# A change to a kernel

A Trainium2 kernel in raw Bass. Each change is traced through the code before it is run; then its result is given, and at the end why.

## The inputs

The reference program's inputs, by name, type and shape:

~~~text
x: float32 [16, 64, 256]
ctx_2048: float32 [16, 64, 256]
L0_xattn_wq: float32 [256, 256]
L0_xattn_bq: float32 [256]
L0_xattn_wkv: float32 [512, 256]
L0_xattn_bkv: float32 [512]
L0_xattn_wp: float32 [256, 256]
L0_xattn_bp: float32 [256]
L0_ffn_gate_weight: float32 [8, 256]
L0_ffn_gate_w: float32 [8, 176, 256]
L0_ffn_up_w: float32 [8, 176, 256]
L0_ffn_down_w: float32 [8, 256, 176]
L0_ffn_sh_gate_w: float32 [352, 256]
L0_ffn_sh_up_w: float32 [352, 256]
L0_ffn_sh_down_w: float32 [256, 352]
L1_xattn_Wq: float32 [256, 2048]
L1_xattn_Wk: float32 [256, 2048]
L1_xattn_Wv: float32 [256, 2048]
L1_xattn_Wo: float32 [2048, 256]
L1_ffn_W: float32 [256, 256]
L1_ffn_b: float32 [256]
L1_ffn_lora_A: float32 [8, 16, 256]
L1_ffn_lora_B: float32 [8, 256, 16]
L1_ffn_gate_w: float32 [8, 256]
L1_ffn_gate_b: float32 [8]
L2_xattn_Wh: float32 [2, 128, 128]
L2_xattn_wg_w: float32 [256, 256]
L2_xattn_wo_w: float32 [256, 256]
L2_xattn_gn_gamma: float32 [256]
L2_xattn_gn_beta: float32 [256]
L2_ffn_Wg: float32 [256, 8]
L2_ffn_W1: float32 [8, 256, 704]
L2_ffn_W3: float32 [8, 256, 704]
L2_ffn_W2: float32 [8, 704, 256]
L3_ffn_W_q: float32 [256, 128]
L3_ffn_keys: float32 [2, 64, 64]
L3_ffn_down_embed: float32 [512, 256]
L3_ffn_up_embed: float32 [512, 256]
L3_ffn_gate_w: float32 [256, 1024]
L3_ffn_up_w: float32 [256, 1024]
L3_ffn_down_w: float32 [1024, 256]
~~~

## The kernel

This version passes the check below. Parts that the changes do not touch are left out, as marked.

~~~python
import itertools
from contextlib import ExitStack, contextmanager
import concourse.bass as bass
import numpy as np
from concourse import mybir
F32 = mybir.dt.float32
I32 = mybir.dt.int32
U32 = mybir.dt.uint32
ALU = mybir.AluOpType
ACT = mybir.ActivationFunctionType
AX = mybir.AxisListType
P = 128
T = 1024
D = 256
KB = D // P
NT = T // P
SEQ = 64
SEQS = T // SEQ
LOADED = 16
# ... lines 20 to 23 left out
EXPERTS = 8
TILES = 2 * T // P + EXPERTS - 1
# ... lines 26 to 29 left out
class Chain:
    def __init__(self, eng, sem, passed):
        self.eng, self.sem, self.passed, self.base, self.n = eng, sem, passed, 0, 0
    def step(self, ins):
        ins.then_inc(self.sem, 1)
        self.n += 1
        self.eng.wait_ge(self.sem, self.base + self.n)
    def mark(self, ins):
        ins.then_inc(self.sem, 1)
        self.n += 1
    def wait(self):
        self.eng.wait_ge(self.sem, self.base + self.n)
# ... lines 42 to 53 left out
        self.base, self.n = start + trips * per, 0
class Core:
    def __init__(self, nc, ctx, dram):
        self.nc, self.ctx, self.dram = nc, ctx, dram
# ... lines 58 to 60 left out
    def sb(self, name, shape, dt=F32):
        return self.ctx.enter_context(self.nc.sbuf_tensor(name, shape, dt))
# ... lines 63 to 79 left out
    def take(self, *dims, dt=F32, rows=P):
        n = int(np.prod(dims))
        assert self.at + n <= self.width, (self.at, n, self.width)
        ap = self.buf[0:rows, self.at:self.at + n]
        self.at += n
        if dt != F32:
            ap = ap.bitcast(dt)
        if len(dims) > 1:
            names = "abcde"[:len(dims)]
            ap = ap.rearrange(f"p ({' '.join(names)}) -> p {' '.join(names)}",
                              **{c: d for c, d in zip(names[1:], dims[1:])})
        return ap
def bc(ap, axis, n):
    shape = list(ap.shape)
    return ap.unsqueeze(axis).broadcast_to(shape[:axis] + [n] + shape[axis:])
def shared(nc, ctx, dram):
    k = Core(nc, ctx, dram)
    k.X = k.sb("X", [P, NT, D])
    k.CTXT = k.sb("CTXT", [P, KB, T])
    k.XNT = k.sb("XNT", [P, KB, T])
    k.xs = [k.sb(f"xs{p}", [P, D]) for p in (0, 1)]
    k.xT = [k.sb(f"xT{p}", [P, KB, P]) for p in (0, 1)]
    k.st = [k.sb(f"st{p}", [P, 6]) for p in (0, 1)]
    k.mv = [k.sb(f"mv{p}", [P, 2]) for p in (0, 1)]
    k.ve = [k.sb(f"ve{p}", [P, 1]) for p in (0, 1)]
    k.rstd = [k.sb(f"rstd{p}", [P, 1]) for p in (0, 1)]
    k.ident = k.sb("ident", [P, P])
    k.ones = k.sb("ones", [P, P])
    k.tri = k.sb("tri", [P, P])
# ... lines 109 to 115 stand in the diff
    k.strip1 = k.sb("strip1", [P, 4])
    k.col8 = k.sb("col8", [P, 4, 32])
    k.strips = k.sb("strips", [P, 2, 4, 4])
    k.strip_ok = k.sem("strip_ok")
    k.bank = k.ctx.enter_context(nc.psum_tensor("bank", [P, 8, 512], F32))
    k.big = k.sb("big", [P, 38200])
    k.arena_buf, k.early, k.late = k.big[:, 0:16200], k.big[:, 16200:29400], k.big[:, 29400:38200]
    k.sh_g, k.sh_u, k.sh_d = k.sb("shared_g", [P, KB, 352]), k.sb("shared_u", [P, KB, 352]), k.sb("shared_d", [P, 3, D])
    k.gates = k.sb("gates", [P, 2, KB, EXPERTS])
    k.bias0 = k.sb("bias0", [P, D + 4])
    k.moe, k.moe_at = None, None
    k.x_tile = k.sem("x_tile")
# ... lines 128 to 139 left out
def constants(k):
    def pool(e):
        e.memset(k.ident[:, :], 0.0).then_inc(k.const, 1)
        e.memset(k.ones[:, :], 1.0).then_inc(k.const, 1)
        e.memset(k.tri[:, :], 1.0).then_inc(k.const, 1)
# ... lines 145 to 151 stand in the diff
        e.iota(k.slot_no[:, :], pattern=[[1, TILES]], base=0, channel_multiplier=0,
               allow_small_or_imprecise_dtypes=True).then_inc(k.const, 1)
        e.wait_ge(k.const, 9)
        e.affine_select(out=k.ident[:, :], in_=k.ident[:, :], compare_op=ALU.not_equal, fill=1.0,
                        base=0, pattern=[[-1, P]], channel_multiplier=1).then_inc(k.const, 1)
        e.affine_select(out=k.tri[:, :], in_=k.tri[:, :], compare_op=ALU.is_ge, fill=0.0,
                        base=-1, pattern=[[1, P]], channel_multiplier=-1).then_inc(k.const, 1)
        e.affine_select(out=k.lower[:, :, :], in_=k.lower[:, :, :], compare_op=ALU.is_ge, fill=0.0,
                        base=-1, pattern=[[1, EXPERTS], [-1, EXPERTS]], channel_multiplier=0)\
# ... lines 161 to 166 left out
        e.affine_select(out=k.strips[:, 0], in_=k.strips[:, 0], compare_op=ALU.is_ge, fill=0.0, base=0,
                        pattern=[[-32, 4], [-8, 4]], channel_multiplier=1)
        e.affine_select(out=k.strips[:, 1], in_=k.strips[:, 1], compare_op=ALU.not_equal, fill=1.0, base=0,
                        pattern=[[-32, 4], [-1, 4]], channel_multiplier=1)
        e.affine_select(out=k.col8[:, :, :], in_=k.col8[:, :, :], compare_op=ALU.is_ge, fill=0.0, base=0,
                        pattern=[[-8, 4], [1, 32]], channel_multiplier=0).then_inc(k.strip_ok, 1)
        e.wait_ge(k.strip_ok, 2)
        e.affine_select(out=k.strips[:, 0], in_=k.strips[:, 0], compare_op=ALU.is_ge, fill=0.0, base=7,
                        pattern=[[32, 4], [8, 4]], channel_multiplier=-1)
        e.affine_select(out=k.col8[:, :, :], in_=k.col8[:, :, :], compare_op=ALU.is_ge, fill=0.0, base=7,
                        pattern=[[8, 4], [-1, 32]], channel_multiplier=0).then_inc(k.strip_ok, 1)
# ... lines 178 to 189 left out
    return dict(pool=pool, pe=pe, act=act, dve=dve)
# ... lines 191 to 211 left out
def ln_tiles_dve(e, k, ch, at0, free=None, then=None):
# ... lines 213 to 238 left out
    ch.step(e.tensor_reduce(am, src, AX.X, ALU.max, apply_absolute_value=True))
# ... lines 240 to 249 left out
def attention_qdq(k, l):
    H, HD = 16, 16
    HP, RG, R = H // 2, 4, 32
    at0 = 8 * l
    done0 = LOADED + 8 * l
    A = Arena(k.arena_buf, 16200)
    W = Arena(k.early, 3472)
# ... lines 257 to 268 left out
    mx, ri = [A.take(H) for _ in (0, 1)], [A.take(H) for _ in (0, 1)]
# ... lines 270 to 273 left out
    S = {n: k.sem("a0_" + n) for n in per_tile + ("wq_ld", "wk_ld", "wp_ld", "w_dq", "w_ps", "w_sb", "hd", "p_sb",
                                                 "pt_ps", "pt_sb")}
# ... lines 276 to 281 left out
    def sp(e):
        e.dma_start(wn[0], g["wq"]).then_inc(S["wq_ld"], 16)
        e.dma_start(bqk, g["bqk"]).then_inc(S["wk_ld"], 16)
        e.dma_start(wk, g["wkT"]).then_inc(S["wk_ld"], 16)
        e.dma_start(k.CTXT[:, :, :], g["ctxT"]).then_inc(k.ctx_ld, 16)
        e.dma_start(wv, g["wvT"]).then_inc(S["wk_ld"], 16)
        for dst, src in ((wn[1], g["wp"]), (bv, g["bv"]),
                         (bp, g["bp"].partition_broadcast(P))):
            e.dma_start(dst, src).then_inc(S["wp_ld"], 16)
    def pool(e):
# ... lines 292 to 297 left out
        e.affine_select(out=head, in_=head, compare_op=ALU.is_ge, fill=0.0, base=0,
                        pattern=[[-HD, RG * 2]], channel_multiplier=1).then_inc(k.masks, 1)
        e.wait_ge(k.masks, masks0 + 4)
        e.affine_select(out=head, in_=head, compare_op=ALU.is_ge, fill=0.0, base=HD - 1,
                        pattern=[[HD, RG * 2]], channel_multiplier=-1).then_inc(k.masks, 1)
# ... lines 303 to 306 left out
        for p in (0, 1):
            e.affine_select(out=ones[p], in_=ones[p], compare_op=ALU.is_ge, fill=0.0, base=0,
                            pattern=[[0, H], [-SEQ, 2]], channel_multiplier=1).then_inc(k.masks, 1)
        e.wait_ge(k.masks, masks0 + 9)
        for p in (0, 1):
            e.affine_select(out=ones[p], in_=ones[p], compare_op=ALU.is_ge, fill=0.0, base=SEQ - 1,
                            pattern=[[0, H], [SEQ, 2]], channel_multiplier=-1).then_inc(k.masks, 1)
# ... lines 314 to 334 left out
    def dve(e):
        ch = k.chain(e, "dve")
# ... lines 337 to 343 left out
        def maxima(t):
# ... lines 345 to 349 left out
            e.tensor_tensor(pr[p], s, bc(m, 3, SEQ), ALU.subtract).then_inc(S["d_sb"], 1)
# ... lines 351 to 358 left out
        def result(t):
            e.wait_ge(S["y_ps"], t + 1)
            e.wait_ge(S["x_pre"], t + 1)
            e.tensor_tensor(k.X[:, t, :], k.X[:, t, :], k.bank[:, V, D:2 * D], ALU.add).then_inc(k.x_tile, 1)
# ... lines 363 to 371 left out
        e.tensor_tensor(bkm, bc(odd, 1, KB), bc(bqk[:, 2:4], 2, 2), ALU.mult).then_inc(S["hd"], 1)
        normalise(1)
        e.wait_ge(k.x_tile, done0)
# ... lines 375 to 456 left out
    def pe(e):
# ... lines 458 to 485 left out
        def values(t):
            if t >= 3:
                e.wait_ge(k.x_tile, done0 + t - 2)
# ... lines 489 to 534 left out
        def result(t):
# ... lines 536 to 539 left out
            mm(e, bank[:, V, D:2 * D], [(oT[t % 2][:, kb], wT[1][:, kb]) for kb in range(KB)]).then_inc(S["y_ps"], 1)
# ... lines 541 to 570 left out
    return dict(sp=sp, pool=pool, dve=dve, act=act, pe=pe)
def rank_dve(e, ch, k, mask, s, n, ra, rb):
# ... lines 573 to 575 left out
    ch.mark(e.tensor_tensor(a, bc(s, 2, n), bc(s, 3, n), ALU.is_gt))
    ch.step(e.tensor_tensor(b, bc(s, 2, n), bc(s, 3, n), ALU.is_equal))
    ch.step(e.tensor_tensor(b, b, bc(k.lower[:, 0:n, 0:n], 1, groups), ALU.mult))
    ch.step(e.tensor_tensor(a, a, b, ALU.add))
    ch.step(e.tensor_reduce(mask, a, AX.X, ALU.add))
    ch.step(e.tensor_scalar(mask, mask, 2.0, None, ALU.is_lt))
# ... lines 582 to 588 stand in the diff
    NB = -(-F // row)
    FP = NB * row
    RING, YS = 4, 2
    LAG = 1 if shared_expert else 0
    WGU, WD = KB * 2 * F, NB * D
    STRIDE = WGU + WD
# ... lines 595 to 601 stand in the diff
    A = Arena(k.big[:, low:3384], 3384 - low)
    hot = A.take(2, NT, P)
    slot = A.take(2, NT, TILES)
    LG, EX, W8, MK, PRE, CN = [A.take(NT, E) for _ in range(6)]
    DM = LG
    mxr, smr, rir, sumd = [A.take(NT) for _ in range(4)]
    pos, pt, pr = [A.take(2, NT) for _ in range(3)]
# ... lines 609 to 611 left out
    eidf = A.take(TILES)
    run, invT = [hot[:, 1, 3 + n].rearrange("p (t e) -> p t e", e=E) for n in range(4)], hot[:, 1, 7]
    ra, rb = hot[:, 0, 0:4].rearrange("p t m -> p (t m)"), hot[:, 0, 4:8].rearrange("p t m -> p (t m)")
    eq = hot[:, 1, 0:3].rearrange("p t m -> p (t m)")[:, 0:TILES * E].rearrange("p (s e) -> p s e", e=E)
    A = Arena(k.big[:, low:3384], 3384 - low)
    h1, hh, hT = A.take(F), A.take(FP), A.take(NB, P)
    xgT = [A.take(KB, P) for _ in (0, 1)]
    ys = [A.take(D) for _ in range(YS)]
    if shared_expert:
        A = Arena(k.big[:, 3384:16200], 16200 - 3384)
        XN = A.take(NT, D)
        ring = A.take(2 * RING, D)
        hT = [hT, A.take(NB, P)]
        FS, FB = 352, (128, 128, 96)
        sg, sh = [A.take(512) for _ in (0, 1)], A.take(2, len(FB), 512)
        shg, shu, shd = k.sh_g, k.sh_u, k.sh_d
    else:
# ... lines 629 to 645 stand in the diff
    k.moe_at = {n: start[n] + ends[n] for n in MOE_SEMS}
    TURN, LOGIT, COUNT, INV = 0, 2 + 2 * LAG, 2 + 2 * LAG, 3 + 2 * LAG
    if shared_expert:
        GU, HT, Y, XT = (4, 5), (6, 7), (0, 1), (2, 3)
# ... lines 650 to 652 left out
    def after(e, name, n):
        e.wait_ge(S[name], start[name] + n)
    def tell(ins, name, n=1):
        return ins.then_inc(S[name], n)
    def sp(e):
        if shared_expert:
            for dst, src in ((gw, g[prefix + "_gate"]), (shg[:, :, :], g["sh_g"]), (shu[:, :, :], g["sh_u"]),
                             (shd[:, 0:2], g["sh_d"][0:256].rearrange("(b p) d -> p b d", p=P)),
                             (shd[0:96, 2], g["sh_d"][256:352])):
                tell(e.dma_start(dst, src), "gate_ld", 16)
        else:
            tell(e.dma_start(gw, g[prefix + "_gate"]), "gate_ld", 16)
        order = [(x, 0) for x in range(E)] if shared_expert else \
            [(x, d) for d, group in ((2, (3, 4)), (3, (1, 2, 5)), (5, (0, 6, 7))) for x in group]
        for x, d in order:
            if d:
                e.wait_ge(k.x_tile, LOADED + 8 * min(d, l))
            w = WB[:, x * STRIDE:(x + 1) * STRIDE]
            tell(e.dma_start(w[:, 0:WGU], g[prefix + "_gu"][x].rearrange("p k f -> p (k f)")), "wts", 16)
            tell(e.dma_start(w[0:row, WGU:STRIDE].rearrange("p (b d) -> p b d", d=D),
# ... lines 673 to 679 stand in the diff
        if shared_expert:
            for n in range(6):
# ... lines 682 to 702 stand in the diff
            ln_stats_dve(e, k, ch, t, t)
        for n in range(4):
            ch.mark(e.memset(run[n][:, 0:NT], 0.0))
            ch.mark(e.memset(sums[n][:, 0:E], 0.0))
        for t in range(NT):
            p = t % 2
            e.wait_ge(k.ln_rstd, at0 + t + 1)
            e.tensor_scalar(XN[:, t], k.X[:, t, :], k.mv[p][:, 0:1], k.rstd[p][:, 0:1], ALU.subtract, ALU.mult)\
# ... lines 711 to 714 left out
        after(e, "lg_ps", NT)
        ch.step(e.tensor_reduce(mxr, lg, AX.X, ALU.max))
        tell(e.tensor_tensor(LG, lg, bc(mxr, 2, E), ALU.subtract), "mx")
        after(e, "ex", 1)
        ch.step(e.tensor_reduce(smr, EX, AX.X, ALU.add))
        ch.step(e.reciprocal(rir, smr))
        ch.step(e.tensor_tensor(EX, EX, bc(rir, 2, E), ALU.mult))
# ... lines 722 to 727 left out
        tell(e.tensor_tensor(W8, EX, MK, ALU.mult), "mk")
        after(e, "mk", 1)
        if not shared_expert:
            ch.step(e.tensor_reduce(smr, W8, AX.X, ALU.add))
            ch.step(e.reciprocal(rir, smr))
            ch.step(e.tensor_tensor(W8, W8, bc(rir, 2, E), ALU.mult))
        after(e, "cnt", 1)
        ch.mark(e.tensor_copy(PRE, k.bank[:, COUNT, 0:NT * E].rearrange("p (t e) -> p t e", e=E)))
# ... lines 736 to 741 left out
        for n, d in enumerate((1, 2, 4)):
            if n == 0:
                ch.mark(e.tensor_tensor(PRE, PRE, OFF, ALU.add))
            ch.step(e.tensor_tensor(sums[n + 1][:, E:2 * E], sums[n][:, E:2 * E], sums[n][:, E - d:2 * E - d], ALU.add))
        bend, before_it = sums[3][:, E:2 * E], sums[3][:, E - 1:2 * E - 1]
        ch.step(e.tensor_scalar(bx, before_it, float(P), 1.0, ALU.mult, ALU.add))
        ch.step(e.tensor_tensor(PRE, PRE, bc(bx, 1, NT), ALU.add))
        ch.step(e.tensor_tensor(DM, PRE, MK, ALU.mult))
# ... lines 750 to 761 stand in the diff
        tell(e.tensor_copy(invT[0:TILES], k.bank[0:TILES, INV, 0:P]), "inv_sb")
        after(e, "inv_t", 1)
        tell(e.tensor_copy(inv, k.bank[:, INV, P:P + TILES]), "inv")
        for d, w in ((pos[:, 0], wA), (pos[:, 1], wB)):
            ch.step(e.tensor_tensor(CN, DM, bc(d, 2, E), ALU.is_equal))
            ch.step(e.tensor_tensor(CN, CN, W8, ALU.mult))
            ch.step(e.tensor_reduce(w, CN, AX.X, ALU.add))
        ch.step(e.tensor_tensor(eq, bc(bend, 1, TILES), bc(k.slot_no[:, :], 2, E), ALU.is_le))
        ch.step(e.tensor_reduce(eidf, eq, AX.X, ALU.add))
        tell(e.tensor_scalar(eid, eidf, E - 1.0, float(STRIDE), ALU.min, ALU.mult), "eid")
# ... lines 772 to 774 left out
        if shared_expert:
            for t in range(NT):
                after(e, "shy_ps", t + 1)
                tell(e.tensor_tensor(k.X[:, t, :], k.X[:, t, :], k.bank[:, SHY[t % 2], 0:D], ALU.add), "shy")
        def product(s):
# ... lines 780 to 788 left out
            tell(ins, "h_sb")
        def turned(s):
            after(e, "ht_ps", s + 1)
            tell(e.tensor_copy(hT[s % 2][:, 4:NB], k.bank[:, HT[0] + 1, 0:(NB - 4) * P]
                               .rearrange("p (b m) -> p b m", m=P)), "ht_dve")
        def result(s):
            after(e, "y_ps", s + 1)
            if s >= YS:
                after(e, f"y_st{s % YS}", 16 * (s // YS))
            tell(e.tensor_copy(ys[s % YS], k.bank[:, Y[s % 2], 0:D]), "y_sb")
        for s in range(TILES):
            product(s)
            if s >= 1 + LAG:
                result(s - 1 - LAG)
            if NB > 4:
                turned(s)
# ... lines 805 to 814 stand in the diff
            e.wait_ge(k.xt_ps, at0 + t + 1 + CREDIT)
            dst = k.XNT[:, :, t * P:(t + 1) * P] if shared_expert else k.xT[t % 2][:, :, :]
            if not shared_expert and t >= 2:
                after(e, "lg_ps", t - 1)
            e.copy(dst, k.bank[:, TURN + t % 2, 0:D].rearrange("p (k m) -> p k m", k=KB)).then_inc(k.xt_sb, 1)
        def shared(n):
            after(e, "sh_ps", n + 1)
            if n >= 2:
                after(e, "sh_h", n - 1)
            m, b = FB[n % 3], SHB[n % 2]
            tell(e.activation(sg[n % 2][0:m], k.bank[0:m, b, :], ACT.Silu), "sh_s")
            tell(e.copy(sh[0:m, n // 3, n % 3], k.bank[0:m, b + 1, :]), "sh_u")
        after(e, "mx", 1)
        tell(e.activation(EX, LG, ACT.Exp), "ex")
        if shared_expert:
            for n in range(6):
                shared(n)
        def rows(s):
# ... lines 833 to 835 left out
            tell(e.copy(xgT[s % 2], k.bank[:, XT[s % 2], 0:D].rearrange("p (k m) -> p k m", k=KB)), "xgt_sb")
        def gate(s):
# ... lines 838 to 840 left out
            src = k.bank[:, GU[s % 2], 0:F] if shared_expert else k.bank[:, 0:NC, 0:chunk]
            dst = h1 if shared_expert else h1.rearrange("p (n c) -> p n c", n=NC)
            tell(e.activation(dst, src, ACT.Silu), "hs")
        def turned(s):
            after(e, "ht_ps", s + 1)
            if s >= 1 + LAG:
                after(e, "y_ps", s - LAG)
# ... lines 848 to 856 stand in the diff
            if s < TILES:
                gate(s)
            if s + 1 < TILES and not LAG:
                rows(s + 1)
            if s >= LAG:
# ... lines 862 to 871 stand in the diff
            if n >= 2 and b == 0:
                after(e, "sh_u", n - 1)
            w, c = (shg, shu)[b], n % 3
            ins = mm(e, bank[0:FB[c], SHB[n % 2] + b, :],
                     [(w[:, kb, c * P:c * P + FB[c]], k.XNT[:, kb, n // 3 * 512:(n // 3 + 1) * 512]) for kb in range(KB)])
            if b == 1:
                tell(ins, "sh_ps")
        def shared_down(t):
            if t == 0:
                after(e, "sh_h", 3)
            if t == 4:
                after(e, "sh_h", 6)
            if t >= 2:
                after(e, "shy", t - 1)
            tell(mm(e, bank[:, SHY[t % 2], 0:D],
                    [(sh[0:n, t // 4, b, t % 4 * P:(t % 4 + 1) * P], shd[0:n, b]) for b, n in enumerate(FB)]), "shy_ps")
# ... lines 888 to 964 left out
        def down(s):
            after(e, "ht_act", s + 1)
            if NB > 4:
                after(e, "ht_dve", s + 1)
            if s >= 1 + LAG:
                after(e, "y_sb", s - LAG)
            for b in range(NB):
                ins = e.matmul(bank[:, Y[s % 2], 0:D], hT[s % 2][0:row, b, :],
                               WB[0:row, bass.ds(at[s] + (WGU + b * D), D)], start=b == 0, stop=b == NB - 1)
            tell(ins, "y_ps")
        place(0)
        turn(0)
        for s in range(TILES + 1 + LAG):
            if s < TILES:
                gate_up(s)
            if LAG and 1 <= s <= TILES:
                turn_h(s - 1)
            if not LAG and s >= 1:
                down(s - 1)
            if s + 1 < TILES:
                turn(s + 1)
            if not LAG and s < TILES:
# ... lines 987 to 993 stand in the diff
    FIRST = 4
    at0, done0 = 8 * l, LOADED + 8 * l
    A = Arena(k.arena_buf, 16200)
    W, W2 = Arena(k.late, 2048), Arena(k.late[:, 6900:8800], 1900)
    w3 = [a.take(3, KB, HD) for a in (W, W, W2, W2)]
    wo = [W.take(D) for _ in (0, 1)]
    qT = [A.take(T) for _ in (0, 1)]
# ... lines 1001 to 1003 left out
    cT = A.take(T)
    mx, sm, ri = A.take(NT), A.take(NT), A.take(NT)
    assert A.at <= 8000
    A = Arena(k.big[:, 8000:16200], 8200)
    kT = [A.take(T) for _ in range(FIRST)]
    v = [A.take(NT, HD) for _ in range(FIRST)]
    S = {n: k.sem("a2_" + n) for n in
         ("w0", "w1", "w2", "w3", "o0", "o1", "f_ps", "f_sb", "s_ps", "d_sb", "p_sb", "pb", "qk_ps", "qk_sb", "v_ps", "v_sb", "pt_ps",
          "pt_act", "pt_dve", "wo_ps", "wo_sb", "c_ps", "c_sb")}
    wsem, osem = [S["w0"], S["w1"], S["w2"], S["w3"]], [S["o0"], S["o1"]]
    g = k.dram
    masks0 = k.count_masks(1)
# ... lines 1016 to 1041 stand in the diff
            ln_rstd_pool(e, k, at0 + t, t % 2)
    def dve(e):
        ch = k.chain(e, "dve")
        e.sem_inc(S["wo_sb"], 2)
# ... lines 1046 to 1052 left out
        def v_copy(h):
            if h < FIRST:
                return
            e.wait_ge(S["v_ps"], h - FIRST + 1)
            e.tensor_copy(v[h % FIRST], k.bank[:, VB:VB + 2, :].rearrange("p b (t d) -> p (b t) d", d=HD))\
                .then_inc(S["v_sb"], 1)
        def softmax(h):
# ... lines 1060 to 1062 left out
            e.tensor_tensor(s_sb, s, bc(mx, 2, SEQ), ALU.subtract).then_inc(S["d_sb"], 1)
# ... lines 1064 to 1067 left out
            e.tensor_tensor(pb[64:128, :, 1], s_sb[64:128], bc(ri[64:128], 2, SEQ), ALU.mult).then_inc(S["pb"], 1)
# ... lines 1069 to 1086 left out
        for j in range(4):
            e.wait_ge(S["wo_ps"], (H - 1) * 4 + (j + 1))
            for t in (2 * j, 2 * j + 1):
                e.tensor_tensor(k.X[:, t], k.X[:, t], k.bank[:, QK0 + j % 2, (t % 2) * D:(t % 2 + 1) * D],
                                ALU.add).then_inc(k.x_tile, 1)
    def act_first(e):
# ... lines 1093 to 1132 left out
    def pe_first(e):
        for h in range(FIRST):
            e.wait_ge(wsem[h], 16)
# ... lines 1136 to 1146 left out
    def pe(e):
# ... lines 1148 to 1151 left out
        e.wait_ge(S["f_sb"], 2 * FIRST)
        def project(h):
            e.wait_ge(wsem[h % FIRST], 16 * (h // FIRST + 1))
# ... lines 1155 to 1176 left out
        def out_proj(h, last=False):
            e.wait_ge(osem[h % 2], 16 * (h // 2 + 1))
            e.wait_ge(S["c_sb"], h + 1)
            for j in range(4):
                if last and j >= 2:
                    e.wait_ge(k.x_tile, done0 + 2 * (j - 1))
# ... lines 1183 to 1189 left out
        def pv(h):
            e.wait_ge(S["pt_act"], h + 1)
            e.wait_ge(S["pt_dve"], h + 1)
            for t in range(NT):
                ins = e.matmul(bank[:, CB + t // 4, (t % 4) * P:(t % 4 + 1) * P], v[h % FIRST][:, t], pT[:, t],
# ... lines 1195 to 1197 left out
        for h in range(H):
            scores(h)
            if h + 1 < H:
# ... lines 1201 to 1203 left out
                if h + 1 >= FIRST:
                    e.wait_ge(S["v_sb"], h + 2 - FIRST)
            turn_p(h)
            if h > 0:
                e.wait_ge(S["qk_sb"], qk_at(min(h + 2, H)) + 2)
# ... lines 1209 to 1215 stand in the diff
    def at(self, i, p, name):
        return i * (2 * len(self.names)) + (2 * self.names.index(name) + p + 1)
    def done(self, ins):
        ins.then_inc(self.sem, 1)
# ... lines 1220 to 1223 left out
def lora_mixture(k, l):
    E, R = EXPERTS, 16
    at0, done0 = 8 * l, LOADED + 8 * l
    A = Arena(k.big[:, 0:3500], 3500)
    W = Arena(k.late[:, 2100:4100], 2000)
    ga = W.take(KB, E + E * R)
# ... lines 1230 to 1239 left out
    S = {n: k.sem("l3_" + n) for n in ("ld", "xa_ps", "xa_sb", "shift", "exp", "xw", "at_ps", "at_sb", "y_ps", "x_pre")}
    g = k.dram
    TURN, XAB = 4, 6
    def sp(e):
        for dst, src in ((ga, g["l3_ga"]), (wt, g["l3_w"]), (lb, g["l3_b"]),
                         (bias, g["l3_bias"].partition_broadcast(P)), (gb, g["l3_gb"].partition_broadcast(P))):
            e.dma_start(dst, src).then_inc(S["ld"], 16)
# ... lines 1247 to 1255 left out
    def dve(e):
        ch = k.chain(e, "dve")
# ... lines 1258 to 1267 left out
        e.tensor_tensor(EX, LG, bc(top, 2, E), ALU.subtract).then_inc(S["shift"], 1)
# ... lines 1269 to 1274 left out
        for t in range(0, NT, 2):
            xa = XA[:, t:t + 2, E:E + E * R].rearrange("p t (e r) -> p t e r", r=R)
            e.tensor_tensor(xa, xa, bc(EX[:, t:t + 2], 3, R), ALU.mult).then_inc(S["xw"], 1)
        for t in range(NT):
            e.wait_ge(S["x_pre"], t + 1)
            e.wait_ge(S["y_ps"], t // 2 * 2 + 2)
            e.tensor_tensor(k.X[:, t, :], k.X[:, t, :], k.bank[:, t // 2, (t % 2) * D:(t % 2 + 1) * D], ALU.add)\
                .then_inc(k.x_tile, 1)
    def act(e):
# ... lines 1284 to 1299 left out
        for t in range(NT):
            e.wait_ge(S["at_ps"], t + 1)
            if t >= 2:
                e.wait_ge(S["y_ps"], t - 1)
            e.copy(xaT[t % 2], k.bank[:, TURN + t % 2, 0:P]).then_inc(S["at_sb"], 1)
    def pe(e):
# ... lines 1306 to 1331 left out
        def low_rank(t):
            e.wait_ge(S["at_sb"], t + 1)
            e.matmul(bank[:, t // 2, (t % 2) * D:(t % 2 + 1) * D], xaT[t % 2], lb, start=False, stop=True,
                     skip_group_check=True).then_inc(S["y_ps"], 1)
# ... lines 1336 to 1349 left out
    return dict(sp=sp, pool=pool, dve=dve, act=act, pe=pe)
def retention_buffers(k):
    W = Arena(k.late[:, 4100:6900], 2800)
    H, HD = 2, 128
# ... lines 1354 to 1359 left out
def retention(k, l):
    H, HD = 2, 128
    at0, done0 = 8 * l, LOADED + 8 * l
    r4 = k.ret
    wh, wg, wo, gam, bet, dn = [r4[n] for n in ("wh", "wg", "wo", "gam", "bet", "dn")]
# ... lines 1365 to 1373 left out
    S = {n: k.sem("r4_" + n) for n in ("q_ps", "q_sb", "wr", "wg", "s_ps", "abd", "o_ps", "var", "root", "yn", "yt_ps",
                                       "yt_sb", "y_ps")}
# ... lines 1376 to 1379 left out
    def sp(e):
        for dst, src in ((wh, g["r4_wh"]), (wg, g["r4_wg"]), (wo, g["r4_wo"]), (dn, g["r4_decay"]),
                         (gam, g["r4_gamma"].partition_broadcast(P)), (bet, g["r4_beta"].partition_broadcast(P))):
            e.dma_start(dst, src).then_inc(r4["ld"], 16)
# ... lines 1384 to 1399 left out
    def dve(e):
        ch = k.chain(e, "dve")
# ... lines 1402 to 1429 left out
        def add(t):
            e.wait_ge(S["y_ps"], t + 1)
            e.tensor_tensor(k.X[:, t, :], k.X[:, t, :], k.bank[:, Y + t % 2, 0:D], ALU.add).then_inc(k.x_tile, 1)
# ... lines 1433 to 1441 left out
    def act(e):
# ... lines 1443 to 1456 left out
        for t in range(NT):
            e.wait_ge(S["yt_ps"], t + 1)
            if t >= 2:
                e.wait_ge(S["y_ps"], t - 1)
            e.copy(yT[t % 2], k.bank[:, TURN + t % 2, 0:D].rearrange("p (k m) -> p k m", k=KB)).then_inc(S["yt_sb"], 1)
    def pe(e):
# ... lines 1463 to 1495 left out
        def project(t):
            e.wait_ge(S["yt_sb"], t + 1)
            if t >= 2:
                e.wait_ge(k.x_tile, done0 + t - 1)
            mm(e, bank[:, Y + t % 2, 0:D], [(yT[t % 2][:, kb], wo[:, kb]) for kb in range(KB)]).then_inc(S["y_ps"], 1)
# ... lines 1501 to 1522 left out
    return dict(sp=sp, pool=pool, dve=dve, act=act, pe=pe)
def decay_masks(heads, n):
    gam = np.float32(1.0) - np.float32(2.0) ** (np.float32(-5.0) - np.arange(heads, dtype=np.float32))
    idx = np.arange(n, dtype=np.float32)
# ... lines 1527 to 1530 left out
def feature_attention(k, l):
    G = 8
    J = 4
    R = 32
    RG = P // R
# ... lines 1536 to 1543 left out
    at0, done0 = 8 * l, LOADED + 8 * l
# ... lines 1545 to 1556 left out
    names = ("ld", "cm", "xm", "cv", "s_ps", "mx", "nt_ps", "nm", "t_ps", "ex", "v_ps", "vs", "o_ps", "od", "v_sb")
    S, start = k.again(names)
    def after(e, name, n):
        e.wait_ge(S[name], start[name] + n)
    def halves(u):
# ... lines 1562 to 1568 stand in the diff
    def pool(e):
        def keys(t):
            if t >= 2:
                after(e, "s_ps", STEPS * UNITS * (t - 1))
            e.tensor_tensor(cm[t % 2], bc(cr[:, t], 1, J), bc(k.strip8[:, :], 2, D), ALU.mult).then_inc(S["cm"], 1)
        def queries(t):
# ... lines 1575 to 1577 left out
            e.tensor_tensor(xm[t % 2], bc(k.xs[t % 2][:, :], 1, J), bc(k.strip8[:, :], 2, D), ALU.mult)\
# ... lines 1579 to 1609 left out
    def dve(e):
        ch = k.chain(e, "dve")
# ... lines 1612 to 1616 left out
        def top(u, r):
# ... lines 1618 to 1622 left out
            e.tensor_reduce(nm[t % 2][:, b, r * R + 2 * jp:r * R + 2 * jp + 2],
                            k.bank[:, SBK + step % SBN, :].rearrange("p (j n) -> p j n", j=2), AX.X, ALU.max,
                            negate=True).then_inc(S["mx"], 1)
# ... lines 1626 to 1629 left out
        def final(t):
            after(e, "v_sb", t + 1)
            e.tensor_tensor(k.X[:, t, :], k.X[:, t, :], tmp, ALU.add).then_inc(k.x_tile, 1)
# ... lines 1633 to 1655 left out
    def act(e):
# ... lines 1657 to 1662 left out
        def exps(u):
            for n, pair in enumerate((B_, A_)):
# ... lines 1665 to 1668 left out
                e.activation(pt[u % 2][:, r].rearrange("p r j n -> p r (j n)"), k.bank[:, r, :], ACT.Exp,
                             scale=float(G) ** -0.5).then_inc(S["ex"], 1)
# ... lines 1671 to 1692 left out
    def pe(e):
# ... lines 1694 to 1780 left out
            if u % UNITS == 1 and t > 0:
                sort(t - 1)
            if u > 0:
                values(u - 1, 1)
# ... lines 1785 to 1791 stand in the diff
    RD, HALF = 64, T // 2
    IB, EB, UB = I // P, NE // P, 4
    MINE, SETS = 4, (0, 2, 6)
    at0, done0 = 8 * l, LOADED + 8 * l
    A, A2 = Arena(k.arena_buf, 16200), Arena(k.late, 8800)
    W = Arena(k.early, 13200)
# ... lines 1798 to 1802 left out
    qT = A.take(T)
# ... lines 1804 to 1808 left out
    iota, eight = W.take(NE), W.take(TOP)
    m0, m1, m8, ex = [W.take(NT, TOP) for _ in range(4)]
# ... lines 1811 to 1819 left out
    S = {n: k.sem("p7_" + n) for n in names}
# ... lines 1821 to 1825 left out
    def sp(e):
        e.wait_ge(k.x_tile, LOADED + 8 * min(l, 6))
        for dst, src in ((wq, g["p7_q"]), (keys, g["p7_keys"]), (wgu, g["p7_gu"]), (de, g["p7_de"]),
                         (ue, g["p7_ue"]), (dn, g["p7_dn"])):
            e.dma_start(dst, src).then_inc(S["ld"], 16)
        e.wait_ge(k.x_tile, LOADED + 8 * l)
        e.dma_start(g["xd"].rearrange("(t p) d -> p t d", p=P), k.X[:, :, :]).then_inc(S["xd"], 16)
        e.wait_ge(S["xd"], 16)
        e.dma_start(XP.rearrange("p (j h) d -> p j h d", h=2), g["xd"].rearrange("(j p h) d -> p j h d", p=P, h=2))\
            .then_inc(S["xp"], 16)
        for u in range(NT):
            e.wait_ge(k.x_tile, done0 + u + 1)
            e.dma_start(rows(u // 2, u % 2), XP[:, u]).then_inc(S["st"], 16)
        e.wait_ge(S["st"], 16 * NT)
# ... lines 1840 to 1853 left out
    def dve(e):
        ch = k.chain(e, "dve")
# ... lines 1856 to 1874 left out
        def both(b):
# ... lines 1876 to 1882 left out
            e.tensor_tensor(ex[:, r], m8[:, r], bc(m8[:, r, 0], 2, TOP), ALU.subtract).then_inc(S["top"], 1)
# ... lines 1884 to 1886 left out
        def places(b):
# ... lines 1888 to 1902 left out
            e.tensor_tensor(w8[:, r], ex[:, r], bc(ri[:, r], 2, TOP), ALU.mult).then_inc(S["ix"], 1)
# ... lines 1904 to 1922 left out
        def add(u):
# ... lines 1924 to 1926 left out
            e.tensor_tensor(XP[:, u], XP[:, u], k.bank[:, OUT + u % 2, 0:D], ALU.add).then_inc(k.x_tile, 1)
# ... lines 1928 to 1976 left out
    def act(e):
# ... lines 1978 to 1990 left out
        def exp(b):
            r = slice(UB * b, UB * b + UB)
            e.wait_ge(S["top"], b + 1)
            e.activation(ex[:, r], ex[:, r], ACT.Exp).then_inc(S["exp"], 1)
        def hot(n, pair):
            for m in range(n, n + pair):
# ... lines 1997 to 2003 left out
                e.activation(away[m % 2], iota, ACT.Abs, bias=nix[:, u, c:c + 1]).then_inc(S["near"], 1)
# ... lines 2005 to 2049 left out
    def pe(e):
# ... lines 2051 to 2088 left out
        def down(u):
            if u == 0:
                e.wait_ge(S["e_sb"], 2 * EB)
            if u >= 2:
                e.wait_ge(k.x_tile, done0 + u - 1)
# ... lines 2094 to 2138 left out
    return dict(sp=sp, pool=pool, dve=dve, act=act, pe=pe, stores=True)
# ... lines 2140 to 2149 left out
def later_layers(a, rows, cols):
# ... lines 2151 to 2175 left out
    gu = np.stack([a["L3_ffn_gate_w"].reshape(D, 2, 512), a["L3_ffn_up_w"].reshape(D, 2, 512)], axis=2)
    g["p7_gu"] = gu.reshape(KB, P, 4, 512).transpose(1, 0, 2, 3)
    g["p7_de"], g["p7_ue"], g["p7_dn"] = rows(a["L3_ffn_down_embed"].T), rows(a["L3_ffn_up_embed"]), rows(a["L3_ffn_down_w"])
# ... lines 2179 to 2181 left out
    ind = np.tile(np.eye(4, dtype=np.float32), (8, 1)).reshape(8, 4, 4)
    ind = np.concatenate([ind[0:1], np.zeros((7, 4, 4), np.float32)]).reshape(32, 4)
    ind = np.repeat(np.tile(ind, (4, 1))[:, :, None], P, axis=2)
    g["f6_tables"] = np.concatenate([sel.reshape(4, P, P).transpose(1, 0, 2), ind], axis=1)
# ... lines 2186 to 2193 stand in the diff
        out_st = k.sem("out_st")
        block = ctx.enter_context(nc.Block())
        def run(e, who):
# ... lines 2197 to 2202 stand in the diff
                    s[who](e)
        @block.sync
        def _(e):
            xr = dram["x"].rearrange("(t p) d -> p t d", p=P)
            e.dma_start(k.X[:, 0:2, :], xr[:, 0:2]).then_inc(k.x_first, 16)
            e.dma_start(k.X[:, 2:NT, :], xr[:, 2:NT]).then_inc(k.x_tile, 16)
            run(e, "sp")
            if "stores" in stages[-1]:
                return
            e.wait_ge(k.x_tile, LOADED + 8 * (len(stages) - 1))
# ... lines 2213 to 2243 left out
def kernel(**inputs):
# ... lines 2245 to 2248 left out
    arrays, dram = {}, {}
    for name, v in laid_out(a).items():
        arrays[name] = np.ascontiguousarray(v)
        dram[name] = nc.dram_tensor(name, v.shape, mybir.dt.from_np(v.dtype), kind="ExternalInput").ap()
# ... lines 2253 to 2256 left out
~~~

## The check

Each version is built for the chip and then run in the instruction-level simulator with its race detector on. The run must end, and the outputs must be finite and agree with the reference within bounds. A version can fail by a data race, a semaphore race, a deadlock, NaN or inf, wrong values, a read of memory that it has not written, or a refusal by the build. The simulator fills memory that was never written with NaN and refuses most reads of bytes that still belong to an earlier tile.

## Change 1, to the kernel above

~~~diff
--- before.py
+++ after.py
@@ -109,7 +109,7 @@
     k.lower = k.sb("lower", [P, EXPERTS, EXPERTS])
     k.slot_no = k.sb("slot_no", [P, TILES])
     k.row_no = k.sb("row_no", [P, P])
-    k.token_no = k.sb("token_no", [P, NT])
+    k.token_no = k.sb("token_no", [P, 2, NT])
     k.zeros = k.sb("zeros", [P, P])
     k.half = k.sb("half", [P, 1])
     k.strip8 = k.sb("strip8", [P, 4])
@@ -145,7 +145,7 @@
         e.memset(k.lower[:, :, :], 1.0).then_inc(k.const, 1)
         e.iota(k.row_no[:, :], pattern=[[1, P]], base=1, channel_multiplier=0,
                allow_small_or_imprecise_dtypes=True).then_inc(k.const, 1)
-        e.iota(k.token_no[:, :], pattern=[[P, NT]], base=0, channel_multiplier=1,
+        e.iota(k.token_no[:, :, :], pattern=[[T, 2], [P, NT]], base=P, channel_multiplier=1,
                allow_small_or_imprecise_dtypes=True).then_inc(k.const, 1)
         e.memset(k.half[:, :], -0.5).then_inc(k.const, 1)
         e.memset(k.zeros[:, :], 0.0).then_inc(k.const, 1)
@@ -582,7 +582,7 @@
 RANK_STEPS = 6
 MOE_SEMS = ("gate_ld", "wts", "xn_st", "lg_ps", "mx", "ex", "mk", "cnt", "hot", "inv_ps", "inv_sb", "inv_t", "inv", "eid",
             "xg0", "xg1", "xg2", "xg3", "xgt_ps", "xgt_sb", "gu_ps", "hs", "h_sb", "ht_ps", "ht_act", "ht_dve",
-            "y_ps", "y_sb", "y_st0", "y_st1", "ga0", "ga1", "sh_ps", "sh_s", "sh_u", "sh_h", "shy_ps", "shy")
+            "y_ps", "y_sb", "y_st0", "y_st1", "ga0", "ga1", "ga2", "ga3", "sh_ps", "sh_s", "sh_u", "sh_h", "shy_ps", "shy")
 def experts(k, l, F, chunk, row, base, shared_expert, prefix):
     E = EXPERTS
     NC = F // chunk
@@ -595,7 +595,7 @@
     at0, done0 = 8 * l, LOADED + 8 * l
     WB = k.big[:, base:base + E * STRIDE]
     U = Arena(k.big[:, 0:3384], 3384)
-    idx, inv = U.take(2, NT, dt=I32), U.take(TILES, dt=I32)
+    inv = U.take(TILES, dt=I32)
     eid = U.take(TILES, dt=I32)
     wA, wB = U.take(NT), U.take(NT)
     low = U.at
@@ -629,17 +629,19 @@
         XN = k.XNT.ap().rearrange("p k t -> p (k t)").rearrange("p (u d) -> p u d", d=D)
         ring = XN
         hT = [hT, hT]
-    xg, ya = ring[:, 0:RING], ring[:, RING:2 * RING]
+    xg, ya = ring[:, 0:RING], ring.rearrange("p (n q) d -> p n q d", q=2)
     gw = k.gates[:, shared_expert * 1]
     g = k.dram
     xn_d, yg_d = g["xn"], g["yg"]
+    to_xn = xn_d[P:].rearrange("(c t p) d -> t p c d", p=P, t=NT)
+    from_yg = yg_d[P:].rearrange("(c t p) d -> t p c d", p=P, t=NT)
     if k.moe_at is None:
         S = {n: k.sem("m_" + n) for n in MOE_SEMS}
         k.moe, k.moe_at = S, {n: 0 for n in MOE_SEMS}
     S, start = k.moe, dict(k.moe_at)
-    ends = dict(gate_ld=16 * (1 + 4 * shared_expert), wts=16 * 2 * E, xn_st=16 * NT, lg_ps=NT, mx=1, ex=1, mk=1, cnt=1,
+    ends = dict(gate_ld=16 * (1 + 4 * shared_expert), wts=16 * 2 * E, xn_st=16 * (NT + 1), lg_ps=NT, mx=1, ex=1, mk=1, cnt=1,
                 hot=2, inv_ps=1, inv_sb=1, inv_t=1, inv=1, eid=1, xgt_ps=TILES, xgt_sb=TILES, gu_ps=TILES, hs=TILES, h_sb=TILES,
-                ht_ps=TILES, ht_act=TILES, ht_dve=TILES * (NB > 4), y_ps=TILES, y_sb=TILES, ga0=16 * NT, ga1=16 * NT,
+                ht_ps=TILES, ht_act=TILES, ht_dve=TILES * (NB > 4), y_ps=TILES, y_sb=TILES, ga0=32, ga1=32, ga2=32, ga3=32,
                 sh_ps=6, sh_s=6, sh_u=6, sh_h=6, shy_ps=NT, shy=NT)
     ends.update({f"xg{q}": 16 * len(range(q, TILES, RING)) for q in range(RING)})
     ends.update({f"y_st{q}": 16 * len(range(q, TILES, YS)) for q in range(YS)})
@@ -673,7 +675,16 @@
                              g[prefix + "_d"][x].rearrange("(b p) d -> p b d", p=row)), "wts", 16)
         for t in range(NT):
             e.wait_ge(k.ln_out, at0 + t + 1)
-            tell(e.dma_start(xn_d[t * P:(t + 1) * P, :], XN[:, t]), "xn_st", 16)
+            tell(e.dma_start(to_xn[t], bc(XN[:, t], 1, 2)), "xn_st", 16)
+            if t == 0:
+                tell(e.dma_start(xn_d[0:P], XN[:, 0]), "xn_st", 16)
+    def sp_last(e):
+        for q in range(YS):
+            after(e, f"y_st{q}", ends[f"y_st{q}"])
+        for t in range(NT):
+            if t >= 4:
+                e.wait_ge(k.x_tile, done0 + t - 3)
+            tell(e.dma_start(ya[:, t % 4], from_yg[t]), f"ga{t % 4}", 16)
     def pool(e):
         for t in range(NT):
             ln_rstd_pool(e, k, at0 + t, t % 2)
@@ -682,21 +693,23 @@
                 after(e, "sh_u", n + 1)
                 both = sh[0:FB[n % 3], n // 3, n % 3]
                 tell(e.tensor_tensor(both, both, sg[n % 2][0:FB[n % 3]], ALU.mult), "sh_h")
-        after(e, "inv", 1)
-        after(e, "xn_st", 16 * NT)
-        for s in range(TILES):
+        def fetch(s):
             if s >= RING:
                 after(e, "xgt_ps", s - RING + 1)
             tell(e.indirect_dma_start(xg[:, s % RING], None, xn_d, bass.IndirectOffsetOnAxis(ap=inv[:, s:s + 1], axis=0)),
                  f"xg{s % RING}", 16)
-        for q in range(YS):
-            after(e, f"y_st{q}", ends[f"y_st{q}"])
-        for t in range(NT):
-            if t >= 2:
-                e.wait_ge(k.x_tile, done0 + t - 1)
-            for q in (0, 1):
-                tell(e.indirect_dma_start(ya[:, 2 * (t % 2) + q], None, yg_d,
-                                          bass.IndirectOffsetOnAxis(ap=idx[:, q, t:t + 1], axis=0)), f"ga{t % 2}", 16)
+        def deliver(s):
+            after(e, "y_sb", s + 1)
+            tell(e.indirect_dma_start(yg_d, bass.IndirectOffsetOnAxis(ap=inv[:, s:s + 1], axis=0), ys[s % YS], None),
+                 f"y_st{s % YS}", 16)
+        after(e, "inv", 1)
+        after(e, "xn_st", 16 * (NT + 1))
+        for s in range(RING):
+            fetch(s)
+        for s in range(TILES):
+            if s + RING < TILES:
+                fetch(s + RING)
+            deliver(s)
     def dve(e):
         ch = k.chain(e, "dve")
         for t in (0, 1):
@@ -750,12 +763,11 @@
         ch.mark(e.tensor_reduce(pos[:, 0], DM, AX.X, ALU.max))
         ch.step(e.tensor_reduce(sumd, DM, AX.X, ALU.add))
         ch.step(e.tensor_tensor(pos[:, 1], sumd, pos[:, 0], ALU.subtract))
-        ch.mark(e.tensor_scalar(idx, pos, -1.0, None, ALU.add))
         ch.step(e.tensor_scalar(pt, pos, 1.0 / P, -0.5 - 0.5 / P, ALU.mult, ALU.add))
         ch.step(e.tensor_scalar(pt, pt, ROUND, ROUND, ALU.add, ALU.subtract))
         ch.mark(e.scalar_tensor_tensor(pr, pt, -float(P), pos, ALU.mult, ALU.add))
         ch.step(e.tensor_tensor(slot, bc(pt, 3, TILES), bc(bc(k.slot_no[:, :], 1, NT), 1, 2), ALU.is_equal))
-        ch.step(e.tensor_tensor(slot, slot, bc(bc(k.token_no[:, :], 2, TILES), 1, 2), ALU.mult))
+        ch.step(e.tensor_tensor(slot, slot, bc(k.token_no[:, :, :], 3, TILES), ALU.mult))
         for q in (0, 1):
             tell(e.tensor_tensor(hot[:, q], bc(pr[:, q], 2, P), bc(k.row_no[:, :], 1, NT), ALU.is_equal), "hot")
         after(e, "inv_ps", 1)
@@ -805,10 +817,9 @@
         for s in range(TILES - 1 - LAG, TILES):
             result(s)
         for t in range(NT):
-            p = t % 2
-            after(e, f"ga{p}", 32 * (t // 2 + 1))
-            ch.step(e.scalar_tensor_tensor(k.X[:, t], ya[:, 2 * p], wA[:, t:t + 1], k.X[:, t], ALU.mult, ALU.add))
-            e.scalar_tensor_tensor(k.X[:, t], ya[:, 2 * p + 1], wB[:, t:t + 1], k.X[:, t], ALU.mult, ALU.add)\
+            after(e, f"ga{t % 4}", 16 * (t // 4 + 1))
+            ch.step(e.scalar_tensor_tensor(k.X[:, t], ya[:, t % 4, 0], wA[:, t:t + 1], k.X[:, t], ALU.mult, ALU.add))
+            e.scalar_tensor_tensor(k.X[:, t], ya[:, t % 4, 1], wB[:, t:t + 1], k.X[:, t], ALU.mult, ALU.add)\
                 .then_inc(k.x_tile, 1)
     def act(e):
         for t in range(NT):
@@ -848,9 +859,6 @@
             n = min(NB, 4)
             tell(e.copy(hT[s % 2][0:row, 0:n], k.bank[0:row, HT[s % 2], 0:n * P].rearrange("p (b m) -> p b m", m=P)),
                  "ht_act")
-        def store(s):
-            after(e, "y_sb", s + 1)
-            tell(e.dma_start(yg_d[s * P:(s + 1) * P, :], ys[s % YS]), f"y_st{s % YS}", 16)
         after(e, "eid", 1)
         rows(0)
         for s in range(TILES + LAG):
@@ -862,10 +870,6 @@
                 turned(s - LAG)
             if s + 1 < TILES and LAG:
                 rows(s + 1)
-            if s >= 1 + LAG:
-                store(s - 1 - LAG)
-        for s in range(TILES - 1, TILES):
-            store(s)
     def pe(e):
         bank = k.bank
         def share(n, b):
@@ -987,7 +991,7 @@
                 turn_h(s)
             if LAG and s >= 2:
                 down(s - 2)
-    return dict(sp=sp, pool=pool, dve=dve, act=act, pe=pe)
+    return dict(sp=sp, sp_last=sp_last, pool=pool, dve=dve, act=act, pe=pe)
 def attention_wide(k, l):
     H, HD = 16, 128
     HALF = T // 2
@@ -1016,26 +1020,27 @@
     QK0, VB, TB, CB, SB_ = 0, 2, 2, 4, 6
     def qk_at(h):
         return 4 * h - 2 * min(h, FIRST)
+    def load(e, h):
+        e.dma_start(w3[h % FIRST], g["a2_qkv"][h:h + 1].rearrange("h p c k f -> p (h c) k f"))\
+            .then_inc(wsem[h % FIRST], 16)
+    def load_o(e, h):
+        e.dma_start(wo[h % 2], g["a2_o"][h:h + 1].rearrange("h p d -> p (h d)")).then_inc(osem[h % 2], 16)
+    def sp_first(e):
+        for h in range(FIRST):
+            load(e, h)
+        load_o(e, 0)
+        load_o(e, 1)
     def sp(e):
-        def load(h):
-            e.dma_start(w3[h % FIRST], g["a2_qkv"][h:h + 1].rearrange("h p c k f -> p (h c) k f"))\
-                .then_inc(wsem[h % FIRST], 16)
-        def load_o(h):
-            e.dma_start(wo[h % 2], g["a2_o"][h:h + 1].rearrange("h p d -> p (h d)")).then_inc(osem[h % 2], 16)
-        for h in range(FIRST):
-            load(h)
-        load_o(0)
-        load_o(1)
         for h in range(H):
             if h + FIRST < H:
                 if h < FIRST:
                     e.wait_ge(S["qk_ps"], qk_at(h + 1))
                 else:
                     e.wait_ge(S["v_ps"], h - FIRST + 1)
-                load(h + FIRST)
+                load(e, h + FIRST)
             if 1 <= h < H - 1:
                 e.wait_ge(S["wo_ps"], 4 * h)
-                load_o(h + 1)
+                load_o(e, h + 1)
     def pool(e):
         e.memset(pb, 0.0).then_inc(k.masks, 1)
         for t in range(NT):
@@ -1209,7 +1214,7 @@
                 out_proj(h - 1)
             pv(h)
         out_proj(H - 1, last=True)
-    return dict(sp=sp, pool=pool, dve=dve, act=act, pe=pe, pe_first=pe_first, act_first=act_first)
+    return dict(sp=sp, sp_first=sp_first, pool=pool, dve=dve, act=act, pe=pe, pe_first=pe_first, act_first=act_first)
 class Stages:
     def __init__(self, sem, *names):
         self.sem, self.names = sem, names
@@ -1562,7 +1567,7 @@
         return u // UNITS, u % UNITS // 2, u % 2
     def strips(pair):
         return (0, 1) if pair == A_ else (2, 3)
-    def sp(e):
+    def sp_first(e):
         e.wait_ge(k.moe["y_ps"], k.moe_at["y_ps"] - TILES + NT)
         e.dma_start(cr, k.dram["ctx"].rearrange("(t p) d -> p t d", p=P)).then_inc(S["ld"], 16)
         e.dma_start(tables, k.dram["f6_tables"]).then_inc(S["ld"], 16)
@@ -1785,7 +1790,7 @@
         values(NU - 1, 0)
         values(NU - 1, 1)
         sort(NT - 1)
-    return dict(sp=sp, pool=pool, dve=dve, act=act, pe=pe)
+    return dict(sp_first=sp_first, pool=pool, dve=dve, act=act, pe=pe)
 def peer_mlp(k, l):
     I = 1024
     K, TOP, NE = PEER_KEYS, PEER_TOP, PEER_EXPERTS
@@ -2186,8 +2191,8 @@
     return g
 def program(nc, dram, out, which=range(LAYERS)):
     with ExitStack() as ctx:
-        dram = dict(dram, xn=nc.dram_tensor("xn", (T, D), F32, kind="Internal").ap(),
-                    yg=nc.dram_tensor("yg", (TILES * P, D), F32, kind="Internal").ap(),
+        dram = dict(dram, xn=nc.dram_tensor("xn", (2 * T + P, D), F32, kind="Internal").ap(),
+                    yg=nc.dram_tensor("yg", (2 * T + P, D), F32, kind="Internal").ap(),
                     xd=nc.dram_tensor("xd", (T, D), F32, kind="Internal").ap(), out=out)
         k = shared(nc, ctx, dram)
         stages = [constants(k)] + [MAKERS[l](k, n) for n, l in enumerate(which)]
@@ -2197,6 +2202,8 @@
             for n, s in enumerate(stages):
                 if who + "_first" in s:
                     s[who + "_first"](e)
+                if n > 0 and who + "_last" in stages[n - 1]:
+                    stages[n - 1][who + "_last"](e)
                 if n > 1 and who != "sp":
                     e.wait_ge(k.x_tile, LOADED + 8 * (n - 1))
                 if who in s:
~~~

### Trace

1. The diff, in order.
- `token_no` grows to `[P, 2, NT]`, and its iota gets `base=P` and an outer step T.
- `MOE_SEMS` gains ga2 and ga3. `idx` leaves U.
- `ya` becomes a `[P,4,2,D]` view of the whole ring. Views `to_xn` and `from_yg` are added. ends: xn_st 144, ga0..ga3 32 each.
- sp stores each XN tile twice, plus rows 0:128 of `xn_d`. `sp_last` reloads the results. Pool gets `fetch`/`deliver`, the latter an indirect scatter into `yg_d`.
- dve drops `idx`, multiplies slot by the new `token_no`, and waits on ga{t%4}. act loses `store`.
- attention_wide and feature_attention move loads to `sp_first`. xn and yg become 2T+P rows. `run` calls `_last` of the previous stage after `_first`.

2. Token numbers. The iota gives 128 + 1024c + 128t + p. First is 128, last is 128+1024+896+127 = 2175, and 2T+P = 2176 rows, so it is in bounds. All values are small integers and exact in fp32. `bc(k.token_no[:, :, :], 3, TILES)` is [P,2,8,23], the shape of `slot`. The iota still increments `k.const` once, so `wait_ge(k.const, 9)` keeps its count.

3. What does an unused slot row hold? The inversion sums products of `hot` and `slot`, so no match gives 0. `xn_d` row 0 is written by `tell(e.dma_start(xn_d[0:P], XN[:, 0]), "xn_st", 16)`. Pool waits `16 * (NT + 1)` = 144 = 9 DMAs: eight doubled stores and this one. A padding fetch thus reads finite, written data.

4. Views. `xn_d[P:]` has 2048 rows, c=2, t=8, p=128; `to_xn[t]` is [128,2,256], and so is `bc(XN[:, t], 1, 2)`. A repeated source is allowed. Row 128+1024c+128t+p receives token 128t+p, which is the number from step 2.

5. Does choice c meet the right weight? The `slot` product uses q for `pos[:, q]`. `wA` is selected by `pos[:, 0]` and `wB` by `pos[:, 1]`. dve multiplies `ya[:, t % 4, 0]` by wA and `[..., 1]` by wB. `from_yg[t]` lays c second, as `ya` has q second. Every (token, choice) has one slot, so all rows 128..2175 are written before the read. The pairing closes.

6. Pool order. fetch 0..3, then s=0: fetch(4) waits xgt_ps 1, deliver(0) waits y_sb 1. With LAG=1, `down(0)` comes at PE trip 2, after gate_up(2) and turn(3); tile 3 was fetched in the prologue. At s=10: fetch(14) waits xgt_ps 11, deliver(10) waits y_sb 11, and PE needs at most turn(13), whose fetch(13) is issued at s=9. dve's `result(10)` waits y_st0 at 80, the five deliveries 0,2,4,6,8, all issued earlier. Last: s=22 fetches nothing; deliver(22) waits y_sb 23. No cycle.

7. Store counts. y_st0 gets 12 increments of 16 = 192 and y_st1 11 = 176, which match ends. Each DMA's reuse of its semaphore is separated by dve's wait before the next `ys` write, so an early partial completion cannot satisfy another wait.

8. `ya` now overlaps `xg`. `ya[:, 0]` and `ya[:, 1]` cover ring slots 0..3. `sp_last` first waits both full y_st values. Those follow every y_sb, hence every y_ps, hence every turn of `xg`. In layer 5 ring is XNT, whose XN stores closed under the 144 wait before the fetches. Closed.

9. ga counts. t=0..3 go to ga0..ga3 at once. t=4 waits `done0 + 1`, when dve has finished with `ya[:, 0]`, then ga0 rises to 32; dve waits 16 at t=0 and 32 at t=4. t=7 waits done0+4. One DMA per semaphore is in flight. ends 32 carries to the second expert layer.

10. Does moving sp work around deadlock anything? Stage 2's `sp_first` issues six loads with no wait before stage 1's `sp_last`, so `pe_first` still gets `wsem`. Stage 6's waits for eight y_ps, produced by PE without `sp_last`. The moe_at arithmetic is unchanged. Later sp bodies wait only on work after the previous layer. `sp_last` also precedes the peer stage that returns "stores".

11. ACT lost `after(e, "y_sb", s + 1)`. Could `act_first` now hit live data? kT starts at 8000 of big, beyond the ring: 3384+2048+2048 = 7480. Its inputs come from PE's f_ps, queued after down(22), which orders PE's reads of hT and sh. hT reuse keeps the `y_ps` wait in `turned`. Other ACT waits in `rows` and `gate` are in lines left out.

12. xn/yg between layers 1 and 5: layer 5's stores follow x_tile of the later layers, so after layer 1's reads completed.

13. Are two scatters ordered? deliver(s) is ordered after deliver(s-2) through y_st and y_sb, but not after deliver(s-1). Real rows are disjoint. Padding rows all carry index 0: 2944 slots minus 2048 used leaves 896 of them, so neighbouring deliveries both write `yg_d` row 0. The Trainium skill (DMA: Bandwidth & Descriptors) says DMAs through one queue are not ordered and that a repeated row in one scatter keeps one writer's data. So the row's content is undefined. Nothing reads it, since `from_yg` starts at row P and a fetch reads xn, not yg. Numerically harmless; strictly it is an unordered write-write pair on DRAM, which a detector resolving or widening indirect destinations may report.

14. Space: `token_no` adds 8 words, and U shrinks by 16. Two semaphores are added; the total is in lines left out.

15. Weighing. Indices, counts, deadlock order and ring reuse close. The riskiest access is the scatter's shared dump row 0; it is never consumed, and the real rows are closed by the two y_st waits in `sp_last`. The forecast is a pass, with a reported race on that row as the main alternative.

Verdict before the run: it passes the check (chance of passing: 62 in 100).

### Result

The version failed with a data race.

~~~text
RaceCondition: Single-core race (core 0)
WRITE(yg) without proper synchronization with prior op WRITE(yg) that updates m_y_st1 to 160, but this WRITE only waited on m_y_st1 >= 144. Both are SDMA packets (numbered per (queue, engine) ring, over the whole run, in the order their producers registered them): prior is packets on SWDGE queue 0 (qPoolDynamic) engines 13,14,15 (#42 on engine 0); current is packets on SWDGE queue 0 (qPoolDynamic) engines 0,1,2,3,4,5,6,7,8,9,10,11,12,13,14,15 (#43 on engine 0): the two DMAs spray these bytes over their engines differently (or the simulator does not know which engine moves which byte of one of  [cut]
Prior Instruction I-577 :  PL DMACopy out=[dt.float32@yg_set:[[256, 2176], [1, 256]]] in=[dt.float32@big_set+1438:[[38200, 128], [1, 256]], dt.int32@big_set+19:[[38200, 128], [1, 1]], R[Pool_last_index_575]] queue=qPoolDynamic mode=Copy oob_is_err=True cce_op=AluOpType.bypass single_packet=False ant_dge_precooked=False  update:S[m_y_st1]+=16
Current Instruction I-581 :  PL DMACopy out=[dt.float32@yg_set:[[256, 2176], [1, 256]]] in=[dt.float32@big_set+1182:[[38200, 128], [1, 256]], dt.int32@big_set+20:[[38200, 128], [1, 1]], R[Pool_last_index_579]] queue=qPoolDynamic mode=Copy oob_is_err=True cce_op=AluOpType.bypass single_packet=False ant_dge_precooked=False  update:S[m_y_st0]+=16
~~~

## Trying a fix

Step 13 found it. The prior WRITE, bringing `m_y_st1` to 160, is `deliver(19)`; the current one, updating `m_y_st0`, is `deliver(20)`, which is covered only through 144, `deliver(17)`. `deliver` must wait for the preceding store; this keeps the shared padding row.

~~~diff
--- before.py
+++ after.py
@@ -700,4 +700,6 @@
                  f"xg{s % RING}", 16)
         def deliver(s):
+            if s >= 1:
+                after(e, f"y_st{(s - 1) % YS}", 16 * ((s - 1) // YS + 1))
             after(e, "y_sb", s + 1)
             tell(e.indirect_dma_start(yg_d, bass.IndirectOffsetOnAxis(ap=inv[:, s:s + 1], axis=0), ys[s % YS], None),
~~~

Each scatter now follows the full completion of its predecessor, so every pair of writes to row 0 of `yg` is ordered; for `deliver(20)` the new wait is exactly 160. The awaited DMA is already issued and waits on nothing later, so no cycle arises, and the next increment of that semaphore is issued after the wait. Counts and space are unchanged. The remaining risk is a later fault, in `sp_last` or the second expert layer, that this race hid. Chance of passing: 85 in 100.

The patched version passed the check.

The pass confirms that full order between neighbouring scatters cures the fault for the check; no chip ran it. "every pair of writes to row 0 of `yg` is ordered" is too wide: duplicate zeros inside one scatter remain unordered, and the check accepts them. The patch gives up the overlap of neighbouring deliveries, also where they share no row. A separate dump row for odd deliveries would be another place to mend.

## Why change 1 failed

The deciding rule is the check's own: a data race fails the version, and two writes of the same bytes need an order even if nothing reads them. In the kernel before the change, ACT stored each tile to its own `yg_d[s * P:(s + 1) * P, :]`, so neighbouring stores shared no row and needed none. A chip's result would not suffer: `from_yg` starts at `yg_d[P:]`.

On a chip. Only the checker objects to this; by the code and the pages no harm to the result on a chip follows (not run).

The trace in hindsight. Step 13 had the fault, and step 15 set it aside because the row "is never consumed". That assumes the race check asks whether bytes are read later; a write against a prior write needs no reader. Step 13 had already named the missing order before the run; only its weight was misjudged.

Step 13 also overstates that neighbouring deliveries both write row 0; that holds only where both tiles contain padding, which likely explains why the first report comes so late in the loop.

Step 10 says stage 1, 2 and 6 where layers 1, 2 and 6 are meant; `stages[0]` is `constants(k)`, so these are stages 2, 3 and 7. Its sentence "Later sp bodies wait only on work after the previous layer" is false as written: the peer body, layer 7, first waits for `LOADED + 8 * min(l, 6)`, which layers 0 to 5 supply. A wait on such earlier work closes no cycle, so the ordering argument of the step is unaffected. The counts in steps 2, 6, 7, 9 and 14 recount correctly.

To carry over. When a direct store becomes an indirect scatter whose padding indices share one dump row, check that any two scatters that can write the same row are ordered by the full completion of the earlier one, or give them separate dump rows. The reuse of a source buffer does not order a scatter after the one just before it, which reads the other buffer. A row nobody reads still counts as a write-write race under this check.
